# A change to a kernel

A Trainium2 kernel in Tile for eight cores. Each change is traced through the code before it is run; then its result is given, and at the end why.

## The inputs

From the reference program:

~~~python
kernel_name = 'mk_prb_d1_jaxref_r4_a3a1dd'
~~~

The reference program's inputs, by name, type and shape, before any split over the cores:

~~~text
L0_attn_x: bfloat16 [2, 2048, 256]
L0_attn_Wqk_t: bfloat16 [256, 256]
L0_attn_Wv_t: bfloat16 [256, 256]
L0_attn_Wo_t: bfloat16 [256, 256]
L0_attn_tau_t: bfloat16 [16, 1, 1]
L0_attn_Wqk_c: bfloat16 [256, 256]
L0_attn_Wv_c: bfloat16 [256, 256]
L0_attn_Wo_c: bfloat16 [256, 256]
L0_attn_tau_c: bfloat16 [8, 1, 1]
L0_attn_ln1_w: bfloat16 [256]
L0_attn_ln1_b: bfloat16 [256]
L0_attn_ln2_w: bfloat16 [256]
L0_attn_ln2_b: bfloat16 [256]
L0_attn_gamma1: bfloat16 [256]
L0_attn_gamma2: bfloat16 [256]
L0_ffn_router_W: bfloat16 [256, 8]
L0_ffn_router_b: bfloat16 [8]
L0_ffn_W1: bfloat16 [8, 256, 1024]
L0_ffn_b1: bfloat16 [8, 1024]
L0_ffn_W2: bfloat16 [8, 1024, 256]
L0_ffn_b2: bfloat16 [8, 256]
~~~

## The kernel

This version passes the check below. Lines that stand in the diff are not repeated here, as marked.

~~~python
import concourse.bass as bass
import concourse.tile as tile
from concourse import mybir
from concourse.masks import make_identity
dt = mybir.dt
BF, F32 = dt.bfloat16, dt.float32
A = mybir.AluOpType
AF = mybir.ActivationFunctionType
AX = mybir.AxisListType
EPS = 1e-5
ALL = [list(range(8))]
def input_shard_spec():
    head4 = ("core_b", "hbm")
    return {
        "L0_attn_Wqk_t": (None, head4),
        "L0_attn_Wv_t": (None, head4),
        "L0_attn_tau_t": (head4, None, None),
    }
def kernel(tc, ins, outs):
    nc = tc.nc
    V, S, G, PE, SY = nc.vector, nc.scalar, nc.gpsimd, nc.tensor, nc.sync
    out = outs[0]
    x = ins["L0_attn_x"]
    from contextlib import ExitStack
    es = ExitStack()
# ... lines 26 to 41 stand in the diff
        xt = [ct([128, 4, 256], BF, f"xt{P}") for P in range(4)]
        xv = x.rearrange("b (q c2 P t) d -> b P c2 t q d", q=4, c2=2, P=4, t=64)
        for P in range(4):
            for c2 in range(2):
                SY.dma_start(out=xt[P][64 * c2:64 * c2 + 64], in_=xv[bass.ds(bsel, 1), P, c2][0])
        xo = ct([128, 4, 256], BF, "xo")
        xv2 = x.rearrange("b (c P t) d -> b c t P d", c=8, P=4, t=64)
        for b in range(2):
            SY.dma_start(out=xo[64 * b:64 * b + 64], in_=xv2[b, bass.ds(pid, 1)][0])
        wq = ct([128, 2, 64], BF, "wq")
        S.dma_start(out=wq[:], in_=ins["L0_attn_Wqk_t"].rearrange("(k p) c -> p k c", p=128))
        wv = ct([128, 2, 64], BF, "wv")
        S.dma_start(out=wv[:], in_=ins["L0_attn_Wv_t"].rearrange("(k p) c -> p k c", p=128))
        vec8 = ct([8, 128], BF, "vec8")
        for i, n in enumerate(("ln1_w", "ln1_b", "ln2_w", "ln2_b")):
            S.dma_start(out=vec8[2 * i:2 * i + 2], in_=ins["L0_attn_" + n].rearrange("(k p) -> k p", p=128))
        tau4 = ct([128, 4], BF, "tau4")
        S.dma_start(out=tau4[:], in_=ins["L0_attn_tau_t"].rearrange("h a b -> (a b) h").broadcast_to([128, 4]))
        wo = ct([128, 4, 256], BF, "wo")
        G.memset(wo[:], 0.0)
        wov = ins["L0_attn_Wo_t"].rearrange("(R h d) c -> h d R c", h=4, d=16)
        for h in range(4):
            G.dma_start(out=wo[32 * h:32 * h + 16], in_=wov[h])
        gam1 = ct([128, 256], BF, "gam1")
        G.dma_start(out=gam1[:], in_=ins["L0_attn_gamma1"].rearrange("(o c) -> o c", o=1).broadcast_to([128, 256]))
        gam2 = ct([128, 256], BF, "gam2")
        G.dma_start(out=gam2[:], in_=ins["L0_attn_gamma2"].rearrange("(o c) -> o c", o=1).broadcast_to([128, 256]))
        wqc = ct([128, 2, 256], BF, "wqc")
        G.dma_start(out=wqc[:], in_=ins["L0_attn_Wqk_c"].rearrange("(k p) c -> p k c", p=128))
        wvc = ct([128, 2, 256], BF, "wvc")
        G.dma_start(out=wvc[:], in_=ins["L0_attn_Wv_c"].rearrange("(k p) c -> p k c", p=128))
        woc = ct([128, 2, 256], BF, "woc")
        G.dma_start(out=woc[:], in_=ins["L0_attn_Wo_c"].rearrange("(k p) c -> p k c", p=128))
        tauc = ct([128, 2], BF, "tauc")
        tcv = ins["L0_attn_tau_c"].rearrange("(v k) a b -> k (a b) v", k=4)
        for k in range(4):
            G.dma_start(out=tauc[32 * k:32 * k + 32], in_=tcv[k].broadcast_to([32, 2]), allow_slow_non_contiguous=True)
        rw = ct([128, 2, 8], BF, "rw")
        G.dma_start(out=rw[:], in_=ins["L0_ffn_router_W"].rearrange("(k p) c -> p k c", p=128))
        rb = ct([128, 8], BF, "rb")
        G.dma_start(out=rb[:], in_=ins["L0_ffn_router_b"].rearrange("(o c) -> o c", o=1).broadcast_to([128, 8]))
        b1r = ct([64, 128], BF, "b1r")
        G.dma_start(out=b1r[:], in_=ins["L0_ffn_b1"].rearrange("e (f p) -> (e f) p", p=128))
        b2 = ct([8, 256], BF, "b2")
        G.dma_start(out=b2[:], in_=ins["L0_ffn_b2"][:, :])
        idf = ct([128, 128], F32, "idf")
        make_identity(nc, idf[:])
        idb = ct([128, 128], BF, "idb")
        V.tensor_copy(idb[:], idf[:])
        zero1 = ct([128, 1], F32, "zero1")
        V.memset(zero1[:], 0.0)
        def rsq(out_ap, in_ap):
            t = wk.tile([128, 4], F32, name="rsqt")
            n = in_ap.shape[1]
            S.activation(t[:, 0:n], in_ap, AF.Ln)
            S.activation(out_ap, t[:, 0:n], AF.Exp, scale=-0.5)
        pv = miscb()
        PE.transpose(pv[:, 0:8], vec8[:], idb[0:8, 0:8])
        lnv = ct([128, 8], F32, "lnv")
        V.tensor_copy(lnv[:], pv[:, 0:8])
        def lnc(i, k):
            return lnv[:, 2 * i + k:2 * i + k + 1]
        stau = ct([128, 4], F32, "stau")
        V.tensor_scalar(stau[:], tau4[:], 1e-18, 0.5, op0=A.max, op1=A.mult)
        S.activation(stau[:], stau[:], AF.Ln)
        S.activation(stau[:], stau[:], AF.Exp, scale=0.5)
        wp = ct([128, 2, 128], BF, "wp")
        for k in range(2):
            V.scalar_tensor_tensor(
                wp[:, k, 0:64].rearrange("p (h d) -> p h d", d=16),
                wq[:, k, :].rearrange("p (h d) -> p h d", d=16), lnc(0, k),
                stau[:].unsqueeze(2).broadcast_to([128, 4, 16]), op0=A.mult, op1=A.mult)
            V.tensor_scalar(wp[:, k, 64:128], wv[:, k, :], lnc(0, k), None, op0=A.mult)
        lb1 = ct([128, 2, 128], BF, "lb1")
        lb2 = ct([128, 2, 128], BF, "lb2")
        for k in range(2):
            V.tensor_copy(lb1[:, k, :], lnc(1, k).broadcast_to([128, 128]))
            V.tensor_copy(lb2[:, k, :], lnc(3, k).broadcast_to([128, 128]))
        pb = misc()
        for k in range(2):
            PE.matmul(pb[:, 0:64], lhsT=lb1[:, k, :], rhs=wv[:, k, :], start=(k == 0), stop=(k == 1))
        vb = ct([128, 64], F32, "vb")
        V.tensor_copy(vb[:], pb[:, 0:64])
        LT, RT, VA = [], [], []
        for P in range(4):
            LT.append(ct([128, 512], BF, f"LT{P}"))
            RT.append(ct([128, 512], BF, f"RT{P}"))
            VA.append(ct([128, 4, 4, 32], BF, f"VA{P}"))
            G.memset(VA[P][:, :, :, 16:32], 1.0)
        Lx = [ct([128, 4, 4, 32], BF, f"Lx{i}") for i in range(2)]
        Rx = [ct([128, 4, 4, 32], BF, f"Rx{i}") for i in range(2)]
        for i in range(2):
            G.memset(Lx[i][:, :, :, 16:32], 0.0)
            G.memset(Rx[i][:, :, :, 16:32], 0.0)
            G.memset(Lx[i][:, :, :, 19:22], 1.0)
            G.memset(Rx[i][:, :, :, 16:19], 1.0)
        def prep(P):
            st = wk.tile([128, 4, 6], F32, name="st")
            mv = wk.tile([128, 4, 2], F32, name="mv")
            for q in range(4):
                V.bn_stats(st[:, q, :], xt[P][:, q, :])
# ... lines 143 to 173 stand in the diff
            V.tensor_scalar(Lv[:, :, 16], q2[:], -0.5, None, op0=A.mult)
            r1 = wk.tile([128, 16], F32, name="r1")
# ... lines 176 to 183 stand in the diff
            for q in range(4):
# ... lines 185 to 278 stand in the diff
        q0 = ct([128, 256], BF, "q0")
# ... lines 280 to 314 stand in the diff
                    PE.matmul(px[64 * b:64 * b + 64, 0:256], lhsT=rc[:, 4 * b + r, :], rhs=wo[:, r, :],
# ... lines 316 to 336 stand in the diff
            qf = wk.tile([128, 256], BF, name="qf")
# ... lines 338 to 350 stand in the diff
                    for k in range(4):
                        c0 = m * 128 + 32 * k
                        o0 = b * 64 + m * 32
# ... lines 354 to 381 stand in the diff
            cc.remote_dma_broadcast_einops(gr[:], gacc[:], remote_sem=sem, repeat="R p f -> S p R f")
            cc.wait_inc(sem, 16, acquire=[gr[:]])
        Gm = ct([128, 128], F32, "Gm")
        V.tensor_reduce(Gm[:], gr[:].rearrange("p r f -> p f r"), axis=AX.X, op=A.add)
        i32 = ct([128, 32], F32, "i32")
        V.tensor_copy(i32[0:32, :], idf[0:32, 0:32])
        for k in range(1, 4):
            V.tensor_copy(i32[32 * k:32 * k + 32, :], idf[32 * k:32 * k + 32, 32 * k:32 * k + 32])
        ones = ct([128, 128], F32, "ones")
        V.memset(ones[:], 0.0)
        for k in range(4):
            V.memset(ones[32 * k:32 * k + 32, 32 * k:32 * k + 32], 1.0)
        Gd = ct([128, 4, 32], F32, "Gd")
        G3 = Gm[:].rearrange("p (g d) -> p g d", d=32)
        V.tensor_tensor(Gd[:], G3, i32[:].unsqueeze(1).broadcast_to([128, 4, 32]), op=A.mult)
        pqd = misc()
        PE.matmul(pqd[:, 0:128], lhsT=ones[:], rhs=Gd[:].rearrange("p g d -> p (g d)"), start=True, stop=True)
        q2c = ct([128, 4], F32, "q2c")
        V.tensor_reduce(q2c[:], Gd[:], axis=AX.X, op=A.add)
        u = ct([128, 4, 32], F32, "u")
        V.scalar_tensor_tensor(u[:].rearrange("p g d -> p (g d)"), Gm[:], 2.0, pqd[:, 0:128], op0=A.mult, op1=A.subtract)
        V.tensor_tensor(u[:], u[:], q2c[:].unsqueeze(2).broadcast_to([128, 4, 32]), op=A.subtract)
        tcs = ct([128, 2], F32, "tcs")
        V.tensor_scalar(tcs[:], tauc[:], 2048.0 ** -0.5, None, op0=A.mult)
        for b in range(2):
            for m in range(2):
                V.tensor_scalar(u[:, 2 * b + m, :], u[:, 2 * b + m, :], tcs[:, m:m + 1], None, op0=A.mult)
        um = ct([128, 4], F32, "um")
        V.tensor_reduce(um[:], u[:], axis=AX.X, op=A.max)
        V.tensor_tensor(u[:], u[:], um[:].unsqueeze(2).broadcast_to([128, 4, 32]), op=A.subtract)
        S.activation(u[:], u[:], AF.Exp)
        us = ct([128, 4], F32, "us")
        V.tensor_reduce(us[:], u[:], axis=AX.X, op=A.add)
        ur = ct([128, 4], F32, "ur")
        V.reciprocal(ur[:], us[:])
        bd = ct([128, 4, 128], BF, "bd")
        V.memset(bd[:], 0.0)
        for k in range(4):
            sl = slice(32 * k, 32 * k + 32)
            V.tensor_tensor(bd[sl, :, sl], u[sl], ur[sl].unsqueeze(2).broadcast_to([32, 4, 32]), op=A.mult)
        T = ct([128, 4, 256], BF, "T")
        for b in range(2):
            pT = misc()
            for m in range(2):
                PE.matmul(pT[:, m * 256:m * 256 + 256], lhsT=bd[:, 2 * b + m, :], rhs=woc[:, m, :], start=True, stop=True)
            V.tensor_copy(T[:, 2 * b:2 * b + 2, :].rearrange("p m c -> p (m c)"), pT[:])
        fin = ct([128, 4, 256], BF, "fin")
        for P in range(4):
            pf = misc()
            for m in range(2):
                for b in range(2):
                    c0 = P * 128 + 64 * b
                    PE.matmul(pf[64 * b:64 * b + 64, 0:256], lhsT=vT[:, m, c0:c0 + 64], rhs=T[:, 2 * b + m, :],
                              start=(m == 0), stop=(m == 1), tile_position=(0, 64 * b))
            V.tensor_tensor(fin[:, P, :], pf[:, 0:256], base[:, P, :], op=A.add)
        fr = ct([128, 8, 1024], BF, "fr")
        with tc.collective(replica_groups=ALL, shared_outs=[fr[:]], sems=1) as cc:
            (sem,) = cc.sems
            cc.remote_dma_broadcast_einops(fr[:], fin[:].rearrange("p a c -> p (a c)"), remote_sem=sem, repeat="R p f -> S p R f")
            cc.wait_inc(sem, 16, acquire=[fr[:]])
        ov = out.rearrange("b (c P t) d -> b t c P d", c=8, P=4, t=64)
        for b in range(2):
            SY.dma_start(out=ov[b], in_=fr[64 * b:64 * b + 64].rearrange("p c (P d) -> p c P d", P=4))
~~~

## The check

Each version is built for the chip and then run in the instruction-level simulator with its race detector on. The run must end, and the outputs must be finite and agree with the reference within bounds. A version can fail by a data race, a semaphore race, a deadlock, NaN or inf, wrong values, a read of memory that it has not written, or a refusal by the build. The simulator fills memory that was never written with NaN and refuses most reads of bytes that still belong to an earlier tile. Tile gives a tile its slot at its first write; tiles of one tag take their slots in the order in which the code first writes them, while other ready work may be reordered; a deadlock over slots is found when the kernel is built. The race detector takes semaphore waits and drains, with what follows from them, as order. Queue order serves between TensorE's matmuls and transposes, except in the row-tile case below; on another engine it does not order a compute instruction's write after an earlier compute instruction's read, whatever the distance. It also counts as data races, when nothing orders them, two engines on one PSUM bank and 32-partition quadrant, reads included; two matmuls from different row tiles of one tiling mode into one bank and quadrant; and two Pool instructions in which different Q7 cores both read or both write the same 16 partitions, the cores being counted from each operand's start partition. A wait on an engine's compute instruction covers its earlier compute instructions. Most reads of SBUF or PSUM bytes last written under another tensor's name are refused, padding included.

## Change 1, to the kernel above

~~~diff
--- before.py
+++ after.py
@@ -26,16 +26,24 @@
     with es:
         cst = es.enter_context(tc.sbuf_pool(name="cst", bufs=1))
         wk = es.enter_context(tc.sbuf_pool(name="wk", bufs=2))
-        ep = es.enter_context(tc.sbuf_pool(name="ep", bufs=3))
-        sp_ = es.enter_context(tc.psum_pool(name="sps", bufs=2))
+        ep = es.enter_context(tc.sbuf_pool(name="ep", bufs=7))
+        wpl = es.enter_context(tc.sbuf_pool(name="wpl", bufs=6))
+        dr = es.enter_context(tc.tile_pool(name="dram", bufs=1, space=bass.MemoryType.DRAM))
+        sp_ = es.enter_context(tc.psum_pool(name="sps", bufs=3))
         op_ = es.enter_context(tc.psum_pool(name="ops", bufs=1))
-        mp_ = es.enter_context(tc.psum_pool(name="mps", bufs=3))
+        mp_ = es.enter_context(tc.psum_pool(name="mps", bufs=1))
         def ct(shape, dtype, name):
             return cst.tile(shape, dtype, name=name)
+        wide = [True]
         def misc():
-            return mp_.tile([128, 512], F32, name="misc", tag="misc")
+            if wide[0]:
+                return sp_.tile([128, 1024], F32, name="sm", tag="s")[:, 0:512]
+            return mp_.tile([128, 512], F32, name="misc", tag="misc")[:]
         def miscb():
-            return mp_.tile([128, 1024], BF, name="miscb", tag="misc")
+            if wide[0]:
+                return sp_.tile([128, 2048], BF, name="smb", tag="s")[:, 0:1024]
+            return mp_.tile([128, 1024], BF, name="miscb", tag="misc")[:]
+        es.enter_context(tc.manual_schedule(engines={mybir.EngineType.PE, mybir.EngineType.Activation}))
         S.preload_act_table_set("natural_log_exp_and_others")
         pid = SY.partition_id()
         bsel = pid // 4
@@ -143,31 +151,37 @@
                 V.bn_aggr(mv[:, q, :], st[:, q, :])
             sc = wk.tile([128, 4], F32, name="sc")
             V.tensor_scalar(sc[:], mv[:, :, 1], 1.0 + EPS, EPS * EPS + EPS, op0=A.mult, op1=A.add)
+            yield 1
             rsq(sc[:], sc[:])
             nm = wk.tile([128, 4], F32, name="nm")
             V.scalar_tensor_tensor(nm[:], mv[:, :, 0], -1.0, sc[:], op0=A.mult, op1=A.mult)
             z = wk.tile([128, 4, 256], BF, name="z")
             for q in range(4):
-                G.tensor_scalar(z[:, q, :], xt[P][:, q, :], sc[:, q:q + 1], nm[:, q:q + 1], op0=A.mult, op1=A.add)
+                (V if q % 2 else G).tensor_scalar(z[:, q, :], xt[P][:, q, :], sc[:, q:q + 1], nm[:, q:q + 1],
+                                                  op0=A.mult, op1=A.add)
+            yield 1
             pz = miscb()
             for q in range(4):
                 for k in range(2):
                     PE.transpose(pz[:, k * 512 + q * 128:k * 512 + q * 128 + 128], z[:, q, k * 128:k * 128 + 128], idb[:])
             zT = wk.tile([128, 2, 512], BF, name="zT")
-            V.tensor_copy(zT[:].rearrange("p k t -> p (k t)"), pz[:])
+            V.tensor_copy(zT[:].rearrange("p k t -> p (k t)"), pz)
+            yield 1
             pr = misc()
             for q in range(4):
                 for k in range(2):
                     PE.matmul(pr[:, q * 128:q * 128 + 128], lhsT=zT[:, k, q * 128:q * 128 + 128], rhs=wp[:, k, :],
                               start=(k == 0), stop=(k == 1))
-            prv = pr[:].rearrange("p (q c h d) -> p q c h d", q=4, c=2, h=4)
+            prv = pr.rearrange("p (q c h d) -> p q c h d", q=4, c=2, h=4)
             L, R = Lx[P % 2], Rx[P % 2]
             for q in range(4):
                 V.tensor_copy(L[:, q, :, 0:16], prv[:, q, 0])
+            for q in range(4):
                 V.tensor_tensor(VA[P][:, q, :, 0:16], prv[:, q, 1], vb[:].rearrange("p (h d) -> p h d", h=4), op=A.add)
             sq = wk.tile([128, 16, 16], F32, name="sq")
             Lv = L[:].rearrange("p q h d -> p (q h) d")
             Rv = R[:].rearrange("p q h d -> p (q h) d")
+            G.tensor_copy(Rv[:, :, 0:16], Lv[:, :, 0:16])
             V.tensor_tensor(sq[:], Lv[:, :, 0:16], Lv[:, :, 0:16], op=A.mult)
             q2 = wk.tile([128, 16], F32, name="q2")
             V.tensor_reduce(q2[:], sq[:], axis=AX.X, op=A.add)
@@ -176,8 +190,8 @@
             V.scalar_tensor_tensor(r1[:], q2[:], -0.5, Lv[:, :, 16], op0=A.mult, op1=A.subtract)
             V.tensor_copy(Lv[:, :, 17], r1[:])
             V.tensor_tensor(Lv[:, :, 18], r1[:], Lv[:, :, 17], op=A.subtract)
-            G.tensor_copy(Rv[:, :, 0:16], Lv[:, :, 0:16])
             V.tensor_copy(Rv[:, :, 19:22], Lv[:, :, 16:19])
+            yield 2
             pl = miscb()
             for q in range(4):
                 PE.transpose(pl[:, q * 128:q * 128 + 128], L[:, q].rearrange("p h d -> p (h d)"), idb[:])
@@ -185,94 +199,238 @@
                 PE.transpose(pl[:, 512 + q * 128:512 + q * 128 + 128], R[:, q].rearrange("p h d -> p (h d)"), idb[:])
             V.tensor_copy(LT[P][:], pl[:, 0:512])
             V.tensor_copy(RT[P][:], pl[:, 512:1024])
-        for P in range(4):
-            prep(P)
-        for R4 in range(4):
-            V.tensor_mul(wo[:, R4, :], wo[:, R4, :], gam1[:])
-        pb2 = misc()
-        for k in range(2):
-            PE.matmul(pb2[:, 0:256], lhsT=lb2[:, k, :], rhs=wqc[:, k, :], start=(k == 0), stop=(k == 1))
         qcb = ct([128, 256], F32, "qcb")
-        V.tensor_copy(qcb[:], pb2[:, 0:256])
-        pb3 = misc()
-        for m in range(2):
-            for k in range(2):
-                PE.matmul(pb3[:, m:m + 1], lhsT=wvc[:, k, m * 128:m * 128 + 128], rhs=lb2[:, k, 0:1],
-                          start=(k == 0), stop=(k == 1))
         vcb = ct([128, 2], F32, "vcb")
-        V.tensor_copy(vcb[:], pb3[:, 0:2])
         wqc2 = ct([128, 2, 256], BF, "wqc2")
         wvc2 = ct([128, 2, 256], BF, "wvc2")
-        for k in range(2):
-            V.tensor_scalar(wqc2[:, k, :], wqc[:, k, :], lnc(2, k), None, op0=A.mult)
-            V.tensor_scalar(wvc2[:, k, :], wvc[:, k, :], lnc(2, k), None, op0=A.mult)
-            V.tensor_mul(woc[:, k, :], woc[:, k, :], gam2[:])
-        st = wk.tile([128, 4, 6], F32, name="st")
-        mv = wk.tile([128, 4, 2], F32, name="mv")
-        for q in range(4):
-            V.bn_stats(st[:, q, :], xo[:, q, :])
-            V.bn_aggr(mv[:, q, :], st[:, q, :])
-        so = ct([128, 4], F32, "so")
-        V.tensor_scalar(so[:], mv[:, :, 1], EPS, None, op0=A.add)
-        rsq(so[:], so[:])
-        nmo = ct([128, 4], F32, "nmo")
-        V.scalar_tensor_tensor(nmo[:], mv[:, :, 0], -1.0, so[:], op0=A.mult, op1=A.mult)
+        def tailw():
+            for R4 in range(4):
+                V.tensor_mul(wo[:, R4, :], wo[:, R4, :], gam1[:])
+            pb2 = misc()
+            for k in range(2):
+                PE.matmul(pb2[:, 0:256], lhsT=lb2[:, k, :], rhs=wqc[:, k, :], start=(k == 0), stop=(k == 1))
+            V.tensor_copy(qcb[:], pb2[:, 0:256])
+            yield 1
+            pb3 = misc()
+            for m in range(2):
+                for k in range(2):
+                    PE.matmul(pb3[:, m:m + 1], lhsT=wvc[:, k, m * 128:m * 128 + 128], rhs=lb2[:, k, 0:1],
+                              start=(k == 0), stop=(k == 1))
+            V.tensor_copy(vcb[:], pb3[:, 0:2])
+            for k in range(2):
+                V.tensor_scalar(wqc2[:, k, :], wqc[:, k, :], lnc(2, k), None, op0=A.mult)
+                V.tensor_scalar(wvc2[:, k, :], wvc[:, k, :], lnc(2, k), None, op0=A.mult)
+                V.tensor_mul(woc[:, k, :], woc[:, k, :], gam2[:])
+        NB = 11
+        W1, W2 = ins["L0_ffn_W1"], ins["L0_ffn_W2"]
         xn = ct([128, 4, 256], F32, "xn")
-        for q in range(4):
-            V.tensor_scalar(xn[:, q, :], xo[:, q, :], so[:, q:q + 1], nmo[:, q:q + 1], op0=A.mult, op1=A.add)
+        xnb = ct([128, 4, 256], BF, "xnb")
         xnT = ct([128, 2, 512], F32, "xnT")
-        xnTb = ct([128, 2, 512], BF, "xnTb")
-        for k in range(2):
-            pt = misc()
-            for q in range(4):
-                PE.transpose(pt[:, q * 128:q * 128 + 128], xn[:, q, k * 128:k * 128 + 128], idf[:])
-            V.tensor_copy(xnT[:, k, :], pt[:])
-            G.tensor_copy(xnTb[:, k, :], xnT[:, k, :])
+        base = ct([128, 4, 256], F32, "base")
+        gate = ct([128, 4], F32, "gate")
+        posi = ct([128, 4], dt.int32, "posi")
+        b1T = ct([128, NB, 8], F32, "b1T")
+        exi = ct([128, 3], dt.int32, "exi")
+        XD = dr.tile([NB * 128, 256], BF, name="XD")
+        YD = dr.tile([NB * 128, 256], BF, name="YD")
+        zer = ct([128, NB * 256], BF, "zer")
+        G.memset(zer[:], 0.0)
+        XDv = XD[:].rearrange("(n p) d -> p n d", p=128)
+        YDv = YD[:].rearrange("(n p) d -> n p d", p=128)
+        SY.dma_start(out=XDv, in_=zer[:].rearrange("p (n d) -> p n d", d=256))
+        xg = ct([128, NB, 256], BF, "xg")
+        xgT = ct([128, NB, 2, 128], BF, "xgT")
+        i8 = ct([128, 8], F32, "i8")
+        rk = ct([128, 8], F32, "rk")
+        triu = ct([128, 128], BF, "triu")
+        oneb = ct([128, 128], BF, "oneb")
         rwf = ct([128, 2, 8], F32, "rwf")
-        V.tensor_copy(rwf[:], rw[:])
-        plg = misc()
-        for q in range(4):
+        G.iota(i8[:], pattern=[[1, 8]], base=0, channel_multiplier=0, allow_small_or_imprecise_dtypes=True)
+        G.iota(rk[:], pattern=[[-1, 8]], base=8, channel_multiplier=0, allow_small_or_imprecise_dtypes=True)
+        G.memset(oneb[:], 1.0)
+        G.affine_select(out=triu[:], in_=oneb[:], pattern=[[1, 128]], compare_op=A.is_gt, fill=0.0, base=0, channel_multiplier=-1)
+        wtiles = {}
+        def wload(n):
+            w1 = wpl.tile([128, 2, 1024], BF, name="w1", tag="w1")
+            w2 = wpl.tile([128, 8, 256], BF, name="w2", tag="w2")
+            if n < 8:
+                SY.dma_start(out=w1[:], in_=W1[n].rearrange("(k p) f -> p k f", p=128))
+                SY.dma_start(out=w2[:], in_=W2[n].rearrange("(f p) c -> p f c", p=128))
+            else:
+                r = SY.value_load(exi[0:1, n - 8:n - 7], min_val=0, max_val=7)
+                SY.dma_start(out=w1[:], in_=W1.rearrange("e (k p) f -> e p k f", p=128)[bass.ds(r, 1)][0])
+                SY.dma_start(out=w2[:], in_=W2.rearrange("e (f p) c -> e p f c", p=128)[bass.ds(r, 1)][0])
+            wtiles[n] = (w1, w2)
+        def b3(ap):
+            return ap.unsqueeze(2).broadcast_to([128, 4, 8])
+        def b4(ap):
+            return ap.unsqueeze(1).broadcast_to([128, 4, 8])
+        def router():
+            st = wk.tile([128, 4, 6], F32, name="st")
+            mv = wk.tile([128, 4, 2], F32, name="mv")
+            for q in range(4):
+                V.bn_stats(st[:, q, :], xo[:, q, :])
+                V.bn_aggr(mv[:, q, :], st[:, q, :])
+            so = ct([128, 4], F32, "so")
+            V.tensor_scalar(so[:], mv[:, :, 1], EPS, None, op0=A.add)
+            V.tensor_copy(rwf[:], rw[:])
+            yield 1
+            rsq(so[:], so[:])
+            nmo = ct([128, 4], F32, "nmo")
+            V.scalar_tensor_tensor(nmo[:], mv[:, :, 0], -1.0, so[:], op0=A.mult, op1=A.mult)
+            for q in range(4):
+                V.tensor_scalar(xn[:, q, :], xo[:, q, :], so[:, q:q + 1], nmo[:, q:q + 1], op0=A.mult, op1=A.add)
+            for q in range(4):
+                G.tensor_copy(xnb[:, q, :], xn[:, q, :])
+            yield 1
             for k in range(2):
-                PE.matmul(plg[:, q * 8:q * 8 + 8], lhsT=xnT[:, k, q * 128:q * 128 + 128], rhs=rwf[:, k, :],
-                          start=(k == 0), stop=(k == 1))
-        lg = ct([128, 4, 8], F32, "lg")
-        V.tensor_tensor(lg[:], plg[:, 0:32].rearrange("p (q e) -> p q e", e=8),
-                        rb[:].unsqueeze(1).broadcast_to([128, 4, 8]), op=A.add)
-        mx = ct([128, 4], F32, "mx")
-        V.tensor_reduce(mx[:], lg[:], axis=AX.X, op=A.max)
-        V.tensor_tensor(lg[:], lg[:], mx[:].unsqueeze(2).broadcast_to([128, 4, 8]), op=A.subtract)
-        eg = ct([128, 4, 8], F32, "eg")
-        S.activation(eg[:], lg[:], AF.Exp)
-        gs = ct([128, 4], F32, "gs")
-        V.tensor_reduce(gs[:], eg[:], axis=AX.X, op=A.add)
-        gate = ct([128, 4], F32, "gate")
-        V.reciprocal(gate[:], gs[:])
-        rk = ct([128, 8], F32, "rk")
-        G.iota(rk[:], pattern=[[-1, 8]], base=8, channel_multiplier=0, allow_small_or_imprecise_dtypes=True)
-        sc8 = ct([128, 4, 8], F32, "sc8")
-        V.scalar_tensor_tensor(sc8[:], lg[:], 0.0, rk[:].unsqueeze(1).broadcast_to([128, 4, 8]), op0=A.is_ge, op1=A.mult)
-        V.tensor_reduce(mx[:], sc8[:], axis=AX.X, op=A.max)
-        oh = ct([128, 4, 8], F32, "oh")
-        V.tensor_tensor(oh[:], sc8[:], mx[:].unsqueeze(2).broadcast_to([128, 4, 8]), op=A.is_equal)
-        gd = ct([128, 4, 8], F32, "gd")
-        V.tensor_tensor(gd[:], oh[:], gate[:].unsqueeze(2).broadcast_to([128, 4, 8]), op=A.mult)
-        pgt = misc()
-        for q in range(4):
-            PE.transpose(pgt[0:8, q * 128:q * 128 + 128], gd[:, q, :], idf[:])
-        gT = ct([8, 512], BF, "gT")
-        V.tensor_copy(gT[:], pgt[0:8, :])
-        base = ct([128, 4, 256], F32, "base")
-        for q in range(4):
-            pbb = misc()
-            PE.matmul(pbb[:, 0:256], lhsT=gT[:, q * 128:q * 128 + 128], rhs=b2[:], start=True, stop=True)
-            V.tensor_tensor(base[:, q, :], pbb[:, 0:256], xo[:, q, :], op=A.add)
-        pb1 = miscb()
-        PE.transpose(pb1[:, 0:64], b1r[:], idb[0:64, 0:64])
-        b1T = ct([128, 64], F32, "b1T")
-        V.tensor_copy(b1T[:], pb1[:, 0:64])
-        o_acc = []
-        recv, rsem = [], []
-        W1, W2 = ins["L0_ffn_W1"], ins["L0_ffn_W2"]
+                pt = misc()
+                for q in range(4):
+                    PE.transpose(pt[:, q * 128:q * 128 + 128], xn[:, q, k * 128:k * 128 + 128], idf[:])
+                V.tensor_copy(xnT[:, k, :], pt)
+                yield 1
+            plg = misc()
+            for q in range(4):
+                for k in range(2):
+                    PE.matmul(plg[:, q * 8:q * 8 + 8], lhsT=xnT[:, k, q * 128:q * 128 + 128], rhs=rwf[:, k, :],
+                              start=(k == 0), stop=(k == 1))
+            lg = ct([128, 4, 8], F32, "lg")
+            V.tensor_tensor(lg[:], plg[:, 0:32].rearrange("p (q e) -> p q e", e=8), b4(rb[:]), op=A.add)
+            mx = ct([128, 4], F32, "mx")
+            V.tensor_reduce(mx[:], lg[:], axis=AX.X, op=A.max)
+            V.tensor_tensor(lg[:], lg[:], b3(mx[:]), op=A.subtract)
+            sc8 = ct([128, 4, 8], F32, "sc8")
+            V.scalar_tensor_tensor(sc8[:], lg[:], 0.0, b4(rk[:]), op0=A.is_ge, op1=A.mult)
+            V.tensor_reduce(mx[:], sc8[:], axis=AX.X, op=A.max)
+            oh = ct([128, 4, 8], F32, "oh")
+            V.tensor_tensor(oh[:], sc8[:], b3(mx[:]), op=A.is_equal)
+            ohb = ct([128, 4, 8], BF, "ohb")
+            V.tensor_copy(ohb[:], oh[:])
+            yield 2
+            eg = ct([128, 4, 8], F32, "eg")
+            S.activation(eg[:], lg[:], AF.Exp)
+            gs = ct([128, 4], F32, "gs")
+            V.tensor_reduce(gs[:], eg[:], axis=AX.X, op=A.add)
+            V.reciprocal(gate[:], gs[:])
+            gd = ct([128, 4, 8], F32, "gd")
+            V.tensor_tensor(gd[:], oh[:], b3(gate[:]), op=A.mult)
+            pc = misc()
+            for q in range(4):
+                for q1_ in range(q + 1):
+                    PE.matmul(pc[:, q * 8:q * 8 + 8], lhsT=(triu if q1_ == q else oneb)[:], rhs=ohb[:, q1_, :],
+                              start=(q1_ == 0), stop=(q1_ == q))
+            for q in range(4):
+                PE.matmul(pc[:, 32:40], lhsT=oneb[:], rhs=ohb[:, q, :], start=(q == 0), stop=(q == 3))
+            cm = ct([128, 5, 8], F32, "cm")
+            V.tensor_copy(cm[:].rearrange("p a e -> p (a e)"), pc[:, 0:40])
+            cnt = cm[:, 4, :]
+            ext = ct([128, 8], F32, "ext")
+            V.tensor_scalar(ext[:], cnt, 128.0, None, op0=A.is_gt)
+            for th in (256.0, 384.0):
+                V.scalar_tensor_tensor(ext[:], cnt, th, ext[:], op0=A.is_gt, op1=A.add)
+            ob = ct([128, 9], F32, "ob")
+            V.memset(ob[:, 0:1], 0.0)
+            for e in range(8):
+                V.tensor_tensor(ob[:, e + 1:e + 2], ob[:, e:e + 1], ext[:, e:e + 1], op=A.add)
+            exf = ct([128, 3], F32, "exf")
+            t8 = ct([128, 3, 8], F32, "t8")
+            sel = ct([128, 3, 8], F32, "sel")
+            for k in range(3):
+                V.tensor_scalar(t8[:, k, :], ob[:, 1:9], float(k), None, op0=A.is_le)
+            V.tensor_reduce(exf[:], t8[:], axis=AX.X, op=A.add)
+            V.tensor_scalar(exf[:], exf[:], 7.0, None, op0=A.min)
+            V.tensor_copy(exi[:], exf[:])
+            V.tensor_tensor(sel[:], i8[:].unsqueeze(1).broadcast_to([128, 3, 8]),
+                            exf[:].unsqueeze(2).broadcast_to([128, 3, 8]), op=A.is_equal)
+            t4 = ct([128, 4, 8], F32, "t4")
+            pk = ct([128, 4, 4], F32, "pk")
+            V.tensor_tensor(t4[:], cm[:, 0:4, :], oh[:], op=A.mult)
+            V.tensor_reduce(pk[:, 0, :], t4[:], axis=AX.X, op=A.add)
+            V.tensor_tensor(t4[:], b4(ob[:, 0:8]), oh[:], op=A.mult)
+            V.tensor_reduce(pk[:, 1, :], t4[:], axis=AX.X, op=A.add)
+            V.tensor_tensor(t4[:], b4(i8[:]), oh[:], op=A.mult)
+            V.tensor_reduce(pk[:, 2, :], t4[:], axis=AX.X, op=A.add)
+            f1 = ct([128, 4], F32, "f1")
+            V.tensor_scalar(f1[:], pk[:, 0, :], 128.0, None, op0=A.is_ge)
+            g0 = ct([128, 4], F32, "g0")
+            V.tensor_copy(g0[:], f1[:])
+            for th in (256.0, 384.0):
+                V.scalar_tensor_tensor(f1[:], pk[:, 0, :], th, f1[:], op0=A.is_ge, op1=A.add)
+            bl = ct([128, 4], F32, "bl")
+            V.scalar_tensor_tensor(bl[:], f1[:], 7.0, pk[:, 1, :], op0=A.add, op1=A.add)
+            V.tensor_tensor(bl[:], bl[:], pk[:, 2, :], op=A.subtract)
+            V.tensor_tensor(bl[:], bl[:], g0[:], op=A.mult)
+            V.tensor_tensor(bl[:], bl[:], pk[:, 2, :], op=A.add)
+            V.tensor_tensor(bl[:], bl[:], f1[:], op=A.subtract)
+            V.scalar_tensor_tensor(bl[:], bl[:], 128.0, pk[:, 0, :], op0=A.mult, op1=A.add)
+            V.tensor_copy(posi[:], bl[:])
+            for q in range(4):
+                G.indirect_dma_start(out=XD[:], out_offset=bass.IndirectOffsetOnAxis(ap=posi[:, q:q + 1], axis=0),
+                                     in_=xnb[:, q, :], in_offset=None)
+            SY.dma_start(out=xg[:], in_=XDv)
+            for k in range(3):
+                wload(8 + k)
+            yield 2
+            pb1 = miscb()
+            PE.transpose(pb1[:, 0:64], b1r[:], idb[0:64, 0:64])
+            V.tensor_copy(b1T[:, 0:8, :].rearrange("p e f -> p (e f)"), pb1[:, 0:64])
+            tb = ct([128, 8, 8], F32, "tb")
+            for k in range(3):
+                V.tensor_tensor(tb[:], b1T[:, 0:8, :].rearrange("p e f -> p f e"),
+                                sel[:, k:k + 1, :].broadcast_to([128, 8, 8]), op=A.mult)
+                V.tensor_reduce(b1T[:, 8 + k, :], tb[:], axis=AX.X, op=A.add)
+            yield 1
+            pgt = misc()
+            for q in range(4):
+                PE.transpose(pgt[0:8, q * 128:q * 128 + 128], gd[:, q, :], idf[:])
+            gT = ct([8, 512], BF, "gT")
+            V.tensor_copy(gT[:], pgt[0:8, :])
+            yield 1
+            for q2_ in range(2):
+                pbb = misc()
+                for i in range(2):
+                    q = 2 * q2_ + i
+                    PE.matmul(pbb[:, i * 256:i * 256 + 256], lhsT=gT[:, q * 128:q * 128 + 128], rhs=b2[:], start=True, stop=True)
+                V.tensor_tensor(base[:, 2 * q2_:2 * q2_ + 2, :].rearrange("p q d -> p (q d)"), pbb,
+                                xo[:, 2 * q2_:2 * q2_ + 2, :].rearrange("p q d -> p (q d)"), op=A.add)
+                yield 1
+        def moe():
+            yield 7
+            for n0 in range(0, NB, 4):
+                nn = min(4, NB - n0)
+                px = miscb()
+                for n in range(nn):
+                    for k in range(2):
+                        PE.transpose(px[:, (2 * n + k) * 128:(2 * n + k) * 128 + 128],
+                                     xg[:, n0 + n, k * 128:k * 128 + 128], idb[:])
+                V.tensor_copy(xgT[:, n0:n0 + nn].rearrange("p n k t -> p (n k t)"), px[:, 0:nn * 256])
+                yield 1
+            for n in range(NB):
+                w1, w2 = wtiles[n]
+                hT = wk.tile([128, 8, 128], BF, name="hT")
+                for f4 in range(2):
+                    ph = misc()
+                    for f in range(4):
+                        for k in range(2):
+                            PE.matmul(ph[:, f * 128:f * 128 + 128], lhsT=w1[:, k, (4 * f4 + f) * 128:(4 * f4 + f) * 128 + 128],
+                                      rhs=xgT[:, n, k, :], start=(k == 0), stop=(k == 1))
+                    hb = wk.tile([128, 4, 128], BF, name="hb")
+                    V.tensor_tensor(hb[:], ph.rearrange("p (f t) -> p f t", f=4),
+                                    b1T[:, n, 4 * f4:4 * f4 + 4].unsqueeze(2).broadcast_to([128, 4, 128]), op=A.add)
+                    V.tensor_scalar(hT[:, 4 * f4:4 * f4 + 4, :], hb[:], 0.0, None, op0=A.max)
+                    yield 1
+                py = misc()
+                for f in range(8):
+                    PE.matmul(py[:, 0:256], lhsT=hT[:, f, :], rhs=w2[:, f, :], start=(f == 0), stop=(f == 7))
+                ys = wk.tile([128, 256], BF, name="ys")
+                V.tensor_copy(ys[:], py[:, 0:256])
+                SY.dma_start(out=YDv[n], in_=ys[:])
+                yield 1
+            for q in range(4):
+                yg = wk.tile([128, 256], BF, name="yg")
+                G.indirect_dma_start(out=yg[:], out_offset=None, in_=YD[:],
+                                     in_offset=bass.IndirectOffsetOnAxis(ap=posi[:, q:q + 1], axis=0))
+                V.scalar_tensor_tensor(base[:, q, :], yg[:], gate[:, q:q + 1], base[:, q, :], op0=A.mult, op1=A.add)
         vT = ct([128, 2, 512], BF, "vT")
         gacc = ct([128, 128], F32, "gacc")
         V.memset(gacc[:], 0.0)
@@ -280,35 +438,73 @@
         q1 = ct([128, 256], BF, "q1")
         G.memset(q0[:], 0.0)
         G.memset(q1[:], 0.0)
-        def attn(P):
-            O = op_.tile([128, 512], F32, name="O", tag="O")
-            for J in range(16):
-                JP, Jq = J // 4, J % 4
-                s = [sp_.tile([128, 1024], F32, name="s", tag="s") for _ in range(2)]
+        TPAIRS = []
+        TS = {pr_: ct([128, 4, 4, 4, 128], BF, "TS%d%d" % pr_) for pr_ in TPAIRS}
+        Scur, Ecur, Ocur = {}, {}, {}
+        steps = [(P, J) for P in range(4) for J in range(16) if (J // 4, P) not in TPAIRS]
+        def emit_S(k):
+            P, J = steps[k]
+            JP, Jq = J // 4, J % 4
+            s = [sp_.tile([128, 1024], F32, name="s", tag="s") for _ in range(2)]
+            for h in (2, 0, 3, 1):
+                PE.matmul(s[h // 2][:, (h % 2) * 512:(h % 2) * 512 + 512],
+                          lhsT=LT[JP][32 * h:32 * h + 32, Jq * 128:Jq * 128 + 128],
+                          rhs=RT[P][32 * h:32 * h + 32, :], start=True, stop=True, tile_position=(32 * h, 0))
+            Scur[k] = s
+        def emit_exp(k):
+            e = [ep.tile([128, 1024], BF, name="e", tag="e") for _ in range(2)]
+            for i in range(2):
+                S.activation(e[i][:], Scur[k][i][:], AF.Exp)
+            Ecur[k] = e
+        def emit_AV(k):
+            P, J = steps[k]
+            JP, Jq = J // 4, J % 4
+            first = k == 0 or steps[k - 1][0] != P
+            last = k == len(steps) - 1 or steps[k + 1][0] != P
+            if first:
+                Ocur[P] = op_.tile([128, 512], F32, name="O", tag="O")
+            O = Ocur[P]
+            src = [(Pi, b) for Pi in range(P) if (Pi, P) in TPAIRS for b in range(4)] if first else []
+            for h in range(4):
+                PE.matmul(O[32 * h:32 * h + 32, :], lhsT=VA[JP][:, Jq, h, :],
+                          rhs=Ecur[k][h // 2][:, (h % 2) * 512:(h % 2) * 512 + 512],
+                          start=first, stop=last and not src, tile_position=(0, 32 * h))
+            stored[P].extend(src)
+            m = len(stored[P]) if last else min(len(stored[P]), 1)
+            for i in range(m):
+                Pi, b = stored[P].pop(0)
                 for h in range(4):
-                    PE.matmul(s[h // 2][:, (h % 2) * 512:(h % 2) * 512 + 512],
-                              lhsT=LT[JP][32 * h:32 * h + 32, Jq * 128:Jq * 128 + 128],
-                              rhs=RT[P][32 * h:32 * h + 32, :], start=True, stop=True, tile_position=(32 * h, 0))
-                e = [ep.tile([128, 1024], BF, name="e", tag="e") for _ in range(2)]
-                for i in range(2):
-                    S.activation(e[i][:], s[i][:], AF.Exp)
-                for h in range(4):
-                    PE.matmul(O[32 * h:32 * h + 32, :], lhsT=VA[JP][:, Jq, h, :],
-                              rhs=e[h // 2][:, (h % 2) * 512:(h % 2) * 512 + 512],
-                              start=(J == 0), stop=(J == 15), tile_position=(0, 32 * h))
+                    PE.matmul(O[32 * h:32 * h + 32, :], lhsT=VA[Pi][:, b, h, :],
+                              rhs=TS[(Pi, P)][:, b, h].rearrange("p q j -> p (q j)"),
+                              start=False, stop=last and i == m - 1, tile_position=(0, 32 * h))
+        stored = {P: [] for P in range(4)}
+        def emit_T(k, half):
+            P, J = steps[k]
+            JP, Jq = J // 4, J % 4
+            tp = miscb()
+            for h in range(2):
+                for b in range(4):
+                    PE.transpose(tp[:, (4 * h + b) * 128:(4 * h + b) * 128 + 128],
+                                 Ecur[k][half][:, h * 512 + b * 128:h * 512 + b * 128 + 128], idb[:])
+            for h in range(2):
+                V.tensor_copy(TS[(P, JP)][:, :, 2 * half + h, Jq, :],
+                              tp[:, 512 * h:512 * h + 512].rearrange("p (b j) -> p b j", b=4))
+        def finish(P, rcs):
+            osb = wk.tile([128, 512], F32, name="osb")
+            V.tensor_copy(osb[:], Ocur[P][:])
             den = wk.tile([128, 512], F32, name="den")
-            V.stream_shuffle(den[:], O[:], [16 + i % 16 for i in range(32)])
+            V.stream_shuffle(den[:], osb[:], [16 + i % 16 for i in range(32)])
+            yield 1
             S.activation(den[:], den[:], AF.Ln)
             S.activation(den[:], den[:], AF.Exp, scale=-1.0)
             snd = ct([128, 512], BF, f"snd{P}")
-            V.tensor_tensor(snd[:], O[:], den[:], op=A.mult)
+            V.tensor_tensor(snd[:], osb[:], den[:], op=A.mult)
             rc = ct([128, 8, 64], BF, f"rc{P}")
             with tc.collective(replica_groups=ALL, shared_outs=[rc[:]], sems=1) as cc:
                 (sem,) = cc.sems
-                n = cc.remote_dma_broadcast_einops(rc[:], snd[:], remote_sem=sem, rearrange="R p (S t) -> S p R t")
+                cc.remote_dma_broadcast_einops(rc[:], snd[:], remote_sem=sem, rearrange="R p (S t) -> S p R t")
                 cc.wait_inc(sem, 16, acquire=[rc[:]])
-            return rc
-        def tail(P, rc):
+            yield 5
             px = misc()
             for r in range(4):
                 for b in range(2):
@@ -316,21 +512,24 @@
                               start=(r == 0), stop=(r == 3), tile_position=(0, 64 * b))
             x1 = wk.tile([128, 256], F32, name="x1")
             V.tensor_tensor(x1[:], px[:, 0:256], xn[:, P, :], op=A.add)
-            V.tensor_tensor(base[:, P, :], base[:, P, :], x1[:], op=A.add)
             st = wk.tile([128, 6], F32, name="st2")
             mv = wk.tile([128, 2], F32, name="mv2")
             V.bn_stats(st[:], x1[:])
             V.bn_aggr(mv[:], st[:])
             sc = wk.tile([128, 1], F32, name="sc2")
             V.tensor_scalar(sc[:], mv[:, 1:2], EPS, None, op0=A.add)
+            yield 1
             rsq(sc[:], sc[:])
             z2 = wk.tile([128, 256], BF, name="z2")
             V.tensor_scalar(z2[:], x1[:], mv[:, 0:1], sc[:], op0=A.subtract, op1=A.mult)
+            V.tensor_tensor(base[:, P, :], base[:, P, :], x1[:], op=A.add)
+            yield 1
             pt = miscb()
             for k in range(2):
                 PE.transpose(pt[:, k * 128:k * 128 + 128], z2[:, k * 128:k * 128 + 128], idb[:])
             z2T = wk.tile([128, 2, 128], BF, name="z2T")
             V.tensor_copy(z2T[:].rearrange("p k t -> p (k t)"), pt[:, 0:256])
+            yield 1
             pq = misc()
             for k in range(2):
                 PE.matmul(pq[:, 0:256], lhsT=z2T[:, k, :], rhs=wqc2[:, k, :], start=(k == 0), stop=(k == 1))
@@ -338,13 +537,7 @@
             V.tensor_tensor(qf[:], pq[:, 0:256], qcb[:], op=A.add)
             V.tensor_copy(q0[0:64, :], qf[0:64, :])
             V.tensor_copy(q1[64:128, :], qf[64:128, :])
-            pvv = misc()
-            for m in range(2):
-                for k in range(2):
-                    PE.matmul(pvv[:, m * 128:m * 128 + 128], lhsT=wvc2[:, k, m * 128:m * 128 + 128], rhs=z2T[:, k, :],
-                              start=(k == 0), stop=(k == 1))
-            for m in range(2):
-                V.tensor_scalar(vT[:, m, P * 128:P * 128 + 128], pvv[:, m * 128:m * 128 + 128], vcb[:, m:m + 1], None, op0=A.add)
+            yield 1
             pg = misc()
             for b, qb in enumerate((q0, q1)):
                 for m in range(2):
@@ -354,28 +547,68 @@
                         PE.matmul(pg[32 * k:32 * k + 32, o0:o0 + 32], lhsT=qb[:, c0:c0 + 32], rhs=qf[:, c0:c0 + 32],
                                   start=True, stop=True, tile_position=(0, 32 * k))
             V.tensor_tensor(gacc[:], gacc[:], pg[:, 0:128], op=A.add)
-        def moe(e):
-            w1 = wk.tile([128, 2, 1024], BF, name="w1")
-            SY.dma_start(out=w1[:], in_=W1[e].rearrange("(k p) f -> p k f", p=128))
-            w2 = wk.tile([128, 8, 256], BF, name="w2")
-            SY.dma_start(out=w2[:], in_=W2[e].rearrange("(f p) c -> p f c", p=128))
-            hT = wk.tile([128, 8, 512], BF, name="hT")
-            for f in range(8):
-                ph = misc()
+            yield 1
+            pvv = misc()
+            for m in range(2):
                 for k in range(2):
-                    PE.matmul(ph[:], lhsT=w1[:, k, f * 128:f * 128 + 128], rhs=xnTb[:, k, :], start=(k == 0), stop=(k == 1))
-                V.tensor_scalar(hT[:, f, :], ph[:], b1T[:, e * 8 + f:e * 8 + f + 1], 0.0, op0=A.add, op1=A.max)
-            for q in range(4):
-                py = misc()
-                for f in range(8):
-                    PE.matmul(py[:, 0:256], lhsT=hT[:, f, q * 128:q * 128 + 128], rhs=w2[:, f, :], start=(f == 0), stop=(f == 7))
-                V.scalar_tensor_tensor(base[:, q, :], py[:, 0:256], gd[:, q, e:e + 1], base[:, q, :], op0=A.mult, op1=A.add)
-        rcs = []
-        for P in range(4):
-            rcs.append(attn(P))
-            moe(2 * P)
-            moe(2 * P + 1)
-            tail(P, rcs[P])
+                    PE.matmul(pvv[:, m * 128:m * 128 + 128], lhsT=wvc2[:, k, m * 128:m * 128 + 128], rhs=z2T[:, k, :],
+                              start=(k == 0), stop=(k == 1))
+            for m in range(2):
+                V.tensor_scalar(vT[:, m, P * 128:P * 128 + 128], pvv[:, m * 128:m * 128 + 128], vcb[:, m:m + 1], None, op0=A.add)
+        lanes = []
+        def add(prio, g, ready, isprep=False):
+            lanes.append([prio, ready, g, isprep])
+            lanes.sort(key=lambda t: t[0])
+        def advance(k, force=False):
+            for ln in lanes:
+                if ln[1] <= k or (force and ln[3]):
+                    try:
+                        d = next(ln[2])
+                        ln[1] = k + d
+                    except StopIteration:
+                        lanes.remove(ln)
+                    return True
+            return False
+        for _ in prep(0):
+            pass
+        for n in range(8):
+            wload(n)
+        wide[0] = False
+        add(1, prep(1), 0, True)
+        add(2, prep(2), 1, True)
+        add(3, prep(3), 4, True)
+        add(5, router(), 6)
+        add(6, tailw(), 8)
+        moe_added = False
+        emit_S(0)
+        NS = len(steps)
+        for k in range(NS):
+            P, J = steps[k]
+            emit_exp(k)
+            if k + 1 < NS:
+                need = max(steps[k + 1][0], steps[k + 1][1] // 4)
+                while any(0 < l[0] <= need and l[3] for l in lanes):
+                    advance(k, force=True)
+                emit_S(k + 1)
+            isT = (P, J // 4) in TPAIRS
+            advance(k)
+            emit_AV(k)
+            if isT:
+                emit_T(k, 0)
+                advance(k)
+                emit_T(k, 1)
+            else:
+                advance(k)
+            if not moe_added and not any(l[0] == 5 for l in lanes) and k > 6:
+                add(7, moe(), k)
+                moe_added = True
+            if k == NS - 1 or steps[k + 1][0] != P:
+                add(-1 if P < 3 else 10, finish(P, None), k)
+        wide[0] = True
+        k = NS
+        while lanes:
+            advance(k)
+            k += 1
         gr = ct([128, 8, 128], F32, "gr")
         with tc.collective(replica_groups=ALL, shared_outs=[gr[:]], sems=1) as cc:
             (sem,) = cc.sems
~~~

### Trace

1. Hunks in order.
- Pools: `ep` 3 to 7, new `wpl` with 6, a DRAM pool, `sps` 2 to 3, `mps` 3 to 1. `misc`/`miscb` return APs, from tag `s` while `wide[0]`. PE and Activation get a manual schedule.
- `prep` becomes a generator: z split over V and G, the R copy moved up.
- `tailw`, `router`, `moe` become generators: tokens scatter to `XD` in 11 blocks of 128, experts write `YD`, a gather updates `base`.
- Attention splits into `emit_S`, `emit_exp`, `emit_AV`, `finish`. `TPAIRS` is empty.
- A lane scheduler interleaves everything; `wide` flips at start and end.

2. PSUM: does it fit? An `s` tile is [128,1024] F32, 4096 bytes, two banks; three make 6. `ops` is one and `mps` one: 8 of 8. The bf16 form, 2048×2, is also 4096 bytes, and its slice 0:1024 is one bank. Fits.

3. SBUF in bytes per partition, padded to 32.
- `cst` through `vb`: xt 8192, xo 2048, wo 2048, gam 1024, wqc/wvc/woc 3072, the smaller tiles 4320; 20704.
- LT, RT, VA 12288 and Lx, Rx 4096: 37088.
- qcb, vcb, wqc2, wvc2 3104: 40192.
- xn, xnb, xnT, base 14336; gate, posi, b1T, exi 448; zer, xg, xgT 16896; i8, rk, triu, oneb, rwf 640: 72512.
- Router tiles, gT among them, 2880: 75392.
- vT, gacc, q0, q1 3584; snd and rc 8192; gr 4096; Gm to ur 2336; bd, T, fin 5120; fr 16384: 115104.
- `wk`: 16320 a set, twice 32640: 147744. `ep` 7×2048: 162080. `wpl` 6×(4096+4096)=49152: 211232.
The Trainium skill's SBUF page gives about 208 KiB usable. About 1600 bytes remain; it fits, narrowly.

4. Do lanes run producers before consumers? By hand, two `advance` calls per k: k=0 prep1 stage 1; k=1 prep1 s2, prep2 s1; k=2 prep1 s3, prep2 s2. At k=3 `need` is max(0, 4//4)=1, so the forced loop finishes prep1 before `emit_S(4)` reads `LT[1]`. Then prep2 s3; k=4 prep2 s4, prep3 s1; k=6 prep2 ends before `emit_S(8)` at k=7; prep3 ends at k=9, before `emit_S(12)` at k=11. LT, RT and VA are written before every read. `Lx[1]` passes from prep1 to prep3 after prep1 is done.

5. Does `finish(0)` meet an unwritten `base` or `xn`? Router: k=7 s1, k=8 s2 (writes `xn`), k=9 and 10 transposes, k=11 logits, k=13 counts and scatter, k=15 `b1T`, k=16 `gT`, k=17 and 18 the two `base` halves. `finish(0)` enters at the end of k=15: k=16 `osb`, k=17 collective and `yield 5`, k=22 reads `xn`, k=23 `base[:, P, :] + x1`. Both are written earlier. `tailw` ran at k=8 and k=10, so `wo`, `wqc2`, `qcb` and `vcb` are ready too.

6. `O` has one slot. `emit_AV(16)` first-writes O of P=1 and needs O of P=0 released by `V.tensor_copy(osb[:], Ocur[P][:])`. That copy is traced in the first `advance` of k=16, priority -1, before `emit_AV(16)`. The PE wait is met by V, which waits only on AV(15).

7. `mps` has one slot: is any misc tile live over a yield? pz, pr, pl, pt, plg, pb2, pb3, pc, pb1, pgt, pbb, ph, py, px, pq, pg and pvv are each read by V before the next yield, so for the slot PE's next misc writer waits only on V reads traced earlier. V in turn waits on earlier PE work or on slots such as `hT`, freed by earlier PE matmuls. No cycle.

8. `s` slots: S(0) fills two, S(1) takes the third and then one freed by exp(0). `emit_exp(k)` precedes `emit_S(k+1)` in the text, and Activation's manual order never puts exp(k) behind a lane step that needs S(k+1). The four matmuls of `for h in (2, 0, 3, 1)` are different row tiles in four different banks (two tiles of two banks). No row-tile collision.

9. `wpl` has 6 slots for 11 loads. `wload(6)` waits for a w1 slot until moe n=0 is done, and moe needs `SY.dma_start(out=xg[:], in_=XDv)`, traced later on SY. Would SY stall in front of it? SY is outside the manual set, and the check allows other ready work to be reordered past a slot wait. Loads keep their order 0..10. `wtiles[8..10]` are set at k=13, while moe first looks them up after k=27. The `ys` stores do not hold the release of w tiles in a circle: py(2) needs only py(1) copied into one of two `ys` slots.

10. `XD` and `YD`: all 1408 rows of `XD` are zeroed from `zer` before the scatter; DRAM tiles belong to Tile's pool, so scatter after zero, read after scatter, and gather after eleven stores carry waits. The DMA page says queue order gives nothing here; the completion semaphores do it.

11. Indices: `triu` keeps j>p, so `pc` holds the exclusive rank; columns 32:40 hold totals. The groups in that bank run one after another, so `start` clearing bits harms no open group. For rank ≥128: bl = 7+f1+ob−e+e−f1, times 128, plus rank, which is (7+f1+ob)·128 + (rank−128·f1). For rank <128, e·128+rank. With 512 tokens extras total at most 3, so 11 blocks suffice. `exf` counts prefixes ≤k, the right expert, clamped to 7. Rows are unique, as the DMA page requires of a scatter.

12. Biases: `sel[:, k:k+1, :]` picks over e and the reduce leaves f, written to `b1T[:, 8+k, :]` before moe. Zero rows give harmless values never gathered. `hb` and `ys` in bf16 add roundings near 2^-9, small beside bf16 inputs.

13. Operands: G touches only SBUF; the moved copy reads L columns 0:16, written just above. `stream_shuffle` now reads `osb` in SBUF. Pool compute operands all start at partition 0, so no cores cross. All reduces write F32. Slicing an AP (`pT[:]`, `pf[...]`) stays valid.

14. The end: moe takes one stage per k from 27 and ends near k=64; `finish(3)` drains after it under `wide`, when S tiles are released by the last exps. `vT`, `gacc` and `base` are complete before the Gram exchange and `fin`.

15. Weighing: nothing traced reaches a fault. The thinnest places are the roughly 1600 spare SBUF bytes and the blocked `wpl` loads on SY. The riskiest new access is the read of `xg` behind those loads, closed by `SY.dma_start(out=xg[:], in_=XDv)` being free to go first. The forecast is that the version should pass, with a deadlock or a space refusal as the remaining risk.

Verdict before the run: it passes the check (chance of passing: 70 in 100).

### Result

The version passed the check.

## Why change 1 passed

A near version read memory that it had not written, or went out of bounds:

~~~text
concourse.bass_interp.WorkerFailure: Worker process crashed during simulation: 1 (exit code 1), 2 (exit code 1), 3 (exit code 1), 4 (exit code 1), 5 (exit code 1), 6 (exit code 1), 7 (exit code 1), 8 (exit code 1)
Worker 1 raised RuntimeError: Attempt to read data for sbuf tensor LT1_214 (id: 38) accessed memory that's uninitialized
(The other workers' errors are in this exception's `raised`, and on stderr.)
~~~

From that version to this one:

~~~diff
--- before.py
+++ after.py
@@ -557,10 +557,10 @@
                 V.tensor_scalar(vT[:, m, P * 128:P * 128 + 128], pvv[:, m * 128:m * 128 + 128], vcb[:, m:m + 1], None, op0=A.add)
         lanes = []
-        def add(prio, g, ready):
-            lanes.append([prio, ready, g])
+        def add(prio, g, ready, isprep=False):
+            lanes.append([prio, ready, g, isprep])
             lanes.sort(key=lambda t: t[0])
-        def advance(k):
+        def advance(k, force=False):
             for ln in lanes:
-                if ln[1] <= k:
+                if ln[1] <= k or (force and ln[3]):
                     try:
                         d = next(ln[2])
@@ -575,7 +575,7 @@
             wload(n)
         wide[0] = False
-        add(0, prep(1), 0)
-        add(1, prep(2), 1)
-        add(2, prep(3), 4)
+        add(1, prep(1), 0, True)
+        add(2, prep(2), 1, True)
+        add(3, prep(3), 4, True)
         add(5, router(), 6)
         add(6, tailw(), 8)
@@ -587,4 +587,7 @@
             emit_exp(k)
             if k + 1 < NS:
+                need = max(steps[k + 1][0], steps[k + 1][1] // 4)
+                while any(0 < l[0] <= need and l[3] for l in lanes):
+                    advance(k, force=True)
                 emit_S(k + 1)
             isT = (P, J // 4) in TPAIRS
~~~

The easiest place to break is the first read of `LT[1]`. `emit_S(4)` is written at k=3, since each trip writes `emit_S(k + 1)` before its `advance` calls. Lane pacing alone gives `prep(1)` stages at k=0, 1, 2 and 3; the fourth ends in `yield 2`, so `V.tensor_copy(LT[P][:], pl[:, 0:512])` would be written at k=5. A read written before any write has no write to depend on.

The lines that hold are `need = max(steps[k + 1][0], steps[k + 1][1] // 4)` and `while any(0 < l[0] <= need and l[3] for l in lanes):`. At k=3 `need` is 1, so two forced advances run the fourth and fifth stages of `prep(1)` before `emit_S(4)`. `prep(2)` and `prep(3)` end at k=6 and k=9, ahead of the reads written at k=7 and k=11.

The near version lacks `force`, `isprep` and that loop, and its message names `LT1_214` as uninitialized, the tile this count predicts. The prep priorities move from 0, 1, 2 to 1, 2, 3 so that they match P in `0 < l[0] <= need`.

The rule: a producer must precede its consumer in the written order. It follows from the code; the message confirms the failure.

The trace in hindsight. The forecast was right. Step 4 decided it: its stage count and the forced loop at k=3 hold on recount. The space sum of 211232 bytes, about 1600 spare, also recounts.

Step 9 is false in "py(2) needs only py(1) copied": `py` for n=2 also reads `hT` and `w2` of n=2, and the single misc slot passes through n=2's two `ph` tiles first. Step 13 is false in "G touches only SBUF": `G.indirect_dma_start` writes `XD` and reads `YD` in DRAM; none of its operands is PSUM. Step 7 leaves out waits in "V in turn waits on earlier PE work or on slots": V also waits on Activation, as for `den`, and on the SY store that frees a `ys` slot, each of them traced earlier.

Step 9's closing rests on the check's wording that ready work may be reordered, and step 13's "stays valid" on the builder. The pass settles both, and the space doubt, for the build and the simulator. A chip run: not run.

To carry over. When straight-line producers become stages advanced by a loop, count the trip on which each tile's last write is written and compare it with the trip that writes its first read; look for a line that forces the producer to finish first.
